# A change to a kernel

A Trainium2 kernel in raw Bass. Each change is traced through the code before it is run; then its result is given, and at the end why.

## The inputs

The reference program's inputs, by name, type and shape:

~~~text
L0_attn_x: float32 [2, 2048, 128]
L0_attn_Wq: float32 [128, 128]
L0_attn_Wk: float32 [128, 128]
L0_attn_Wv: float32 [128, 128]
L0_attn_Wo: float32 [128, 128]
L0_attn_delta: float32 [128]
L0_attn_G1: float32 [128, 64]
L0_attn_G2: float32 [64, 128]
L0_attn_norm_w: float32 [128]
L0_ffn_wqkv: float32 [2, 128, 1536]
L0_ffn_q_scale: float32 [2, 64]
L0_ffn_k_scale: float32 [2, 64]
L0_ffn_wo: float32 [2, 512, 128]
L0_ffn_ln_g: float32 [2, 128]
L0_ffn_ln_b: float32 [2, 128]
L0_ffn_w1: float32 [2, 128, 682]
L0_ffn_b1: float32 [2, 682]
L0_ffn_w2: float32 [2, 341, 128]
L0_ffn_b2: float32 [2, 128]
L0_c: float32 [2, 128]
L0_wmod: float32 [128, 768]
L1_attn_W_A: float32 [16, 128]
L1_attn_W_V: float32 [128, 128]
L1_attn_W_O: float32 [128, 128]
L1_attn_b_O: float32 [128]
L1_ffn_gate_w: float32 [16, 128]
L1_ffn_expert_w: float32 [16, 128, 128]
L1_ffn_expert_b: float32 [16, 128]
L1_c: float32 [2, 128]
L1_wmod: float32 [128, 768]
~~~

## The kernel

This version passes the check below. Parts that the changes do not touch are left out, as marked.

~~~python
from contextlib import ExitStack
import concourse.bass as bass
import numpy as np
from concourse import mybir
F32 = mybir.dt.float32
BF16 = mybir.dt.bfloat16
U32 = mybir.dt.uint32
ALU = mybir.AluOpType
ACT = mybir.ActivationFunctionType
AX_X = mybir.AxisListType.X
P = 128
B, T, E = 2, 2048, 128
# ... lines 13 to 23 left out
DEPTH, WH, WD, WIN = 2, 8, 64, 64
# ... lines 25 to 29 left out
CH, CD = 16, 8
NE = 16
class Steps:
    def __init__(self, sem, *names):
        self.sem, self.names, self.n = sem, names, 0
# ... lines 35 to 46 left out
def pipeline(eng, stages, n=TILES):
    lag = max(k for _, k in stages)
# ... lines 49 to 61 left out
def rows_bc(ap, n):
    return ap.unsqueeze(1).broadcast_to([ap.shape[0], n, ap.shape[1]])
def cols_bc(ap, w):
    return ap.unsqueeze(2).broadcast_to([ap.shape[0], ap.shape[1], w])
def row_tiles(ap):
    return ap.rearrange("b (n p) e -> p (b n) e", p=P)
class Core:
# ... lines 69 to 73 left out
        self.x = sb("x_rows", [P, TILES, E])
# ... lines 75 to 84 left out
    def sem(self, ctx, name):
        return ctx.enter_context(self.nc.semaphore(name))
SA, CA, GA, SB, CB, GB = range(6)
class Signal:
    def __init__(self, sem, nth=0, per_tile=1, every=1):
        self.sem, self.nth, self.per_tile, self.every = sem, nth, per_tile, every
    def wait(self, eng, t):
        if t >= 0:
            eng.wait_ge(self.sem, t // self.every * self.per_tile + self.nth + 1)
# ... lines 94 to 97 left out
        for f, lag in stages:
            if 0 <= s - lag < n + (more if f is longer else 0):
                f(first + s - lag)
class Phase:
    def __init__(self, stages, first, n, between=None, begin=None, longer=None, more=0):
        self.stages, self.first, self.n = stages, first, n
        self.between, self.begin = between or {}, begin
        self.longer, self.more = longer, more
    def step(self, s):
        if s == 0 and self.begin:
            self.begin()
        if s in self.between:
            self.between[s]()
        for f, lag in self.stages:
            if 0 <= s - lag < self.n + (self.more if f is self.longer else 0):
                f(self.first + s - lag)
# ... lines 114 to 120 left out
def linear_attention(c, y, given, ctx):
# ... lines 122 to 163 left out
    sem = lambda name: c.sem(ctx, "la_" + name)
    signal = lambda name, every=1: Signal(sem(name), every=every)
    def in_turn(name, n, every=1):
        s = sem(name)
        return [Signal(s, k, n, every) for k in range(n)]
# ... lines 169 to 206 left out
        x_rows = row_tiles(inp["L0_attn_x"])
# ... lines 208 to 289 left out
        return Phase([(keys, 1), (modulate, 14), (distances, 1)], 0, TILES, begin=begin,
                     between={**{s: early(s) for s in range(1, 13)}, 16: lambda: given.gpsimd(gp)})
    def vector(dve):
# ... lines 293 to 337 left out
        def scaled(t):
# ... lines 339 to 341 left out
            nc.vector.tensor_tensor(qe[:, t % 3, :, :], dec[:, t % 2, 0:Q_SLOTS, :],
                                    rows_bc(q_bank[:, P * (t % 2):P * (t % 2) + P], Q_SLOTS), ALU.mult)\
              .then_inc(v_prod.sem, 1)
        def keep_levels(t):
            p_att.wait(dve, t)
            p_o.wait(dve, t - 3)
            nc.vector.tensor_tensor(attn[:, t % 3, :, :], kept, rows_bc(keep[:, :], GH), ALU.mult)\
              .then_inc(v_m.sem, 1)
        def base_level(t):
            v_m.wait(dve, t)
            nc.vector.copy_predicated(attn[:, t % 3, :, :], rows_bc(masks[:, 0, :], GH), base)\
# ... lines 353 to 362 left out
        def residual(t):
# ... lines 364 to 384 left out
        def begin():
# ... lines 386 to 389 left out
            step(nc.vector.reciprocal(sig4[:, :], ex4[:, :]))
# ... lines 391 to 393 left out
            step(nc.vector.tensor_copy(lhs[:, :, :], cols_bc(silu[:, :], P)))
# ... lines 395 to 428 left out
        return Phase([(y_statistics, 10), (base_level, 4), (clip, 1), (y_shift, 11), (scaled, 3), (residual, 9),
                      (running_sum, 1), (next_statistics, 1), (update, 4), (gated, 4), (query, 1), (keep_levels, 3)], 0, TILES,
                     between=between, begin=begin)
    def scalar(act):
# ... lines 433 to 546 left out
        return Phase([(decays, 3), (next_normalize, 0), (inverse_rms, 6), (exps, 1), (y_normalize, 14), (logs, 1),
                      (h_columns, 0), (squares, 5), (sigmoids, 1), (end_keys, 2), (y_scale, 10), (values, 1)], 0, TILES,
                     longer=values, more=2, between={s: early(s) for s in range(1, 5)}, begin=begin)
    def tensor(pe):
# ... lines 551 to 599 left out
        def scores(t):
# ... lines 601 to 612 left out
            for level, half in enumerate(EXACT):
                for lo in range(0, P, 2 * half):
                    for h in range(GH):
                        m = product(bk[4 + h], hd(h), lo + half, 3 + level, 3 + level, lo, half, lo + half,
                                    half)
# ... lines 618 to 677 left out
        return Phase([(while_waiting, 4), (turn_h, 0), (after_turn, 0), (output, 4), (scores, 3), (values, 1), (after_values, 0),
# ... lines 679 to 719 left out
class AttentionInputs:
# ... lines 721 to 769 left out
    def scale_table(self, dve, k):
        factor = QK_SCALE if k < 2 else 1.0
        self.c.nc.vector.scalar_tensor_tensor(out=self.tabs[:, k, :, :], in0=self.tabs[:, k, :, :], scalar=factor,
                                              in1=rows_bc(self.scales[:, k, :], NT), op0=ALU.mult,
                                              op1=ALU.mult).then_inc(self.pre, 1)
    def stage(self, sp, phase, l, i, n):
        rows, y, half = self.rows, self.y, E // 2
        k = self.staged % self.IN_RING
        self.staged += 1
        sem, last, issued = self.rows_in[k], i + n, self.rows_issued
        if issued[k]:
            sp.wait_ge(sem, issued[k])
        sp.dma_start(rows[:, i:last, 0:half], y[:, i:last, 0:half]).then_inc(sem, 16)
        sp.dma_start(rows[1:P, i:last, half:E], y[0:P - 1, i:last, half:E]).then_inc(sem, 16)
        issued[k] += 32
        j = i + (i % NT == 0)
        if j < last:
            sp.dma_start(rows[0:1, j:last, half:E], y[P - 1:P, j - 1:last - 1, half:E]).then_inc(sem, 16)
# ... lines 788 to 790 left out
def windowed_attention(c, y, given, ctx):
# ... lines 792 to 814 left out
    def in_turn(name, n):
        sem = c.sem(ctx, "wa_" + name)
        return [Signal(sem, k, n) for k in range(n)]
# ... lines 818 to 820 left out
    a_sk, a_sq = in_turn("a_square_kq", 2)
    v_k, v_q = in_turn("v_rotated_kq", 2)
    v_sum, g_ss = signal("v_sum"), signal("g_ss")
    g_k, g_q = signal("g_k"), signal("g_q")
    a_ls, a_rn = in_turn("a_log_inverse", 2)
    g_qs, g_ks = in_turn("g_scaled_qk", 2)
    p_tq, p_tk = in_turn("p_turned_qk", 2)
    a_qT, a_kT = in_turn("a_columns_qk", 2)
    p_sim = signal("p_sim")
    v_nb = in_turn("v_nb", 2)
    a_exp = in_turn("a_exp", 2)
    v_rrs = in_turn("v_rrs", 2)
    g_p = in_turn("g_p", 2)
# ... lines 834 to 839 left out
    def layer(l, meanwhile, between, left):
# ... lines 841 to 877 left out
        def gpsimd(gp):
# ... lines 879 to 886 left out
            def clip(t):
                v_sum.wait(gp, t)
                sums = ss[:, t % 3, :]
                nc.gpsimd.tensor_scalar_max(sums, sums, 1e-24).then_inc(g_ss.sem, 1)
            def scale_q(t):
# ... lines 892 to 894 left out
                nc.gpsimd.tensor_tensor(q, q, cols_bc(rn[:, t % 4, 0:WH], WD), ALU.mult).then_inc(g_qs.sem, 1)
            def scale_k(t):
# ... lines 897 to 899 left out
                nc.gpsimd.tensor_tensor(k, k, cols_bc(rn[:, t % 4, WH:2 * WH], WD), ALU.mult)\
                  .then_inc(g_ks.sem, 1)
            def scale_p(r):
                def f(t):
                    v_rrs[r].wait(gp, t)
                    p = pr[:, t % 2, r, :, :]
                    nc.gpsimd.tensor_tensor(p, p, cols_bc(rrs[:, t % 2, r, :], P), ALU.mult)\
                      .then_inc(g_p[r].sem, 1)
                return f
            return Phase([(scale_q, 2), (scale_p(1), 4), (scale_k, 2), (add_k, 1), (add_q, 1),
                          (scale_p(0), 3), (clip, 1)], first, TILES,
                         between=None if l else {s: lambda f=f: f(gp) for s, f in between.items()})
        def vector(dve):
            def rotate(k, bank, squared, dst, turned, added, done):
                def f(t):
# ... lines 915 to 919 left out
                    nc.vector.tensor_tensor(heads(dst[:, t % 3, :]), src, rows_bc(cos, WH), ALU.mult)
                    added.wait(dve, t - 2)
                    nc.vector.tensor_tensor(halves(heads(cross)), halves(src)[:, :, ::-1, :],
                                            halves(rows_bc(sin, WH)), ALU.mult).then_inc(done.sem, 1)
                return f
            def norms(t):
                a_sq.wait(dve, t)
                g_ss.wait(dve, t - 3)
                nc.vector.tensor_reduce(ss[:, t % 3, :], sq[:, t % 2, :, :].rearrange("p a (h d) -> p (a h) d", d=WD),
                                        AX_X, ALU.add).then_inc(v_sum.sem, 1)
# ... lines 930 to 940 left out
            def reciprocal(r):
                def f(t):
                    a_exp[r].wait(dve, t)
                    nc.vector.reciprocal(rrs[:, t % 2, r, :], rs[:, t % 2, r, :]).then_inc(v_rrs[r].sem, 1)
# ... lines 945 to 949 left out
            def residual(t):
# ... lines 951 to 958 left out
            return Phase([(o_columns, 5), (reciprocal(1), 4), (rotate_k, 1), (row_max(0), 3), (rotate_q, 1),
                          (row_max(1), 3), (residual, 5), (reciprocal(0), 3), (norms, 1)], first, TILES,
                         between={1: tables_ready})
        def scalar(act):
# ... lines 963 to 966 left out
            def square_q(t):
                p_q.wait(act, t)
                v_sum.wait(act, t - 2)
                nc.scalar.activation(sq[:, t % 2, 0, :], qv_bank, ACT.Square).then_inc(a_sq.sem, 1)
            def square_k(t):
                p_k.wait(act, t)
                v_sum.wait(act, t - 2)
# ... lines 974 to 992 left out
            def exps(r):
                def f(t):
# ... lines 995 to 1000 left out
                    e.then_inc(a_exp[r].sem, 1)
# ... lines 1002 to 1009 left out
            return Phase([(k_columns, 3), (exps(1), 4), (square_k, 1), (inverse_norms, 2), (values, 3),
# ... lines 1011 to 1013 left out
        def tensor(pe):
# ... lines 1015 to 1052 left out
            def scores(t):
# ... lines 1054 to 1058 left out
                for r, bank in enumerate(("even", "odd")):
                    first_use(bank, t)
                    a_exp[r].wait(pe, t - 1)
# ... lines 1062 to 1094 left out
            return Phase([(turn_k, 3), (project_k, 1), (project_v, 3), (turn_h, 0), (values, 5), (scores, 3),
                          (turn_p[0], 4), (project_q, 1), (turn_q, 2), (output, 5), (turn_p[1], 4)], first, TILES,
                         begin=lambda: given.wait_layer(pe, l))
        readers = {"qv": a_v, "k": v_k, "p": a_pT[1], "hw": v_y, "turn": a_kT, "even": a_exp[0], "odd": a_exp[1], "o": v_oT}
        return (sync, gpsimd, vector, scalar, tensor), {at_bank[n]: (reader, last) for n, reader in readers.items()}
    return prepare_gpsimd, layer
class ConvolutionRows:
    IN_MLP = TILES // 4 - 3
    def __init__(self, c, y, ctx):
# ... lines 1104 to 1110 left out
        sem = lambda name: c.sem(ctx, "cv_" + name)
        def in_turn(name, n):
            s = sem(name)
            return [Signal(s, k, n) for k in range(n)]
        self.loaded, self.p_w, self.a_w = sem("loaded"), sem("p_w"), sem("a_w")
        self.g_gated, self.g_rstd = Signal(sem("g_gated")), Signal(sem("g_rstd"))
        self.v_x, self.v_st, self.v_mv, self.v_eps = in_turn("v_x_stat", 4)
# ... lines 1118 to 1138 left out
    def gated(self, gp, g):
        c, t = self.c, self.tiles(self.y, g)
        b = 4 * g // NT
        c.nc.gpsimd.tensor_tensor(t, t, rows_bc(c.mod[:, 0, b, GB, :], 4), ALU.mult).then_inc(self.g_gated.sem, 1)
# ... lines 1143 to 1175 left out
def gated_mlp(c, y, given, ctx, conv):
    nc, inp, bk = c.nc, c.inp, c.bank
    sb = c.sb(ctx)
    GT = 4
# ... lines 1180 to 1193 left out
    def in_turn(name, n):
        s = c.sem(ctx, "ml_" + name)
        return [Signal(s, k, n) for k in range(n)]
    v_bn, v_mv = in_turn("v_bn_mv", 2)
    g_eps, g_rstd = in_turn("g_eps_rstd", 2)
    v_hn, p_hn, a_hn = signal("v_hn"), signal("p_hn"), signal("a_hn")
    p_gate, p_up = in_turn("p_gate", CHUNKS), in_turn("p_up", CHUNKS)
    a_gelu, v_mul = in_turn("a_gelu", CHUNKS), in_turn("v_mul", CHUNKS)
# ... lines 1202 to 1221 left out
    def layer(l, left):
# ... lines 1223 to 1229 left out
        def conv_rows(eng, do, lag):
# ... lines 1231 to 1233 left out
            return [] if more else [(f, lag)]
# ... lines 1235 to 1242 left out
        def gpsimd(gp):
# ... lines 1244 to 1255 left out
            return Phase(conv_rows(gp, conv.inverse_std, 6) + [(inverse_std, 0)] +
                         ([] if more else [(conv_gated, 5)]), first, GROUPS)
        def vector(dve):
# ... lines 1259 to 1285 left out
            def residual(g):
# ... lines 1287 to 1296 left out
            return Phase([(residual, 5)] + conv_rows(dve, conv.statistics, 6) +
# ... lines 1298 to 1300 left out
        def scalar(act):
# ... lines 1302 to 1316 left out
            return Phase([(gelu, 3), (hn_columns, 2)] + conv_rows(act, conv.normalized, 6), first, GROUPS,
                         between=between,
                         begin=lambda: wait_layer(act, l))
        def tensor(pe):
# ... lines 1321 to 1355 left out
            return Phase([(up, 3), (turn, 2), (down, 4)], first, GROUPS, begin=lambda: wait_layer(pe, l),
# ... lines 1357 to 1362 left out
def layers_in_one_block(c, y, given, ctx, conv):
# ... lines 1364 to 1393 left out
    with nc.Block() as block:
# ... lines 1395 to 1402 left out
        def _(dve):
            interleaved([program[2](dve) for program in programs], timetable)
        @block.scalar
        def _(act):
            interleaved([program[3](act) for program in programs], timetable)
# ... lines 1408 to 1417 stand in the diff
    SLOTS = 3
    def __init__(self, c, ctx, y, vall, oall, w_in, wT):
        sb = c.sb(ctx)
        self.c, self.y = c, y
        nc = c.nc
        SP, NQ = SPARSE, QUADS_OF_ROWS
# ... lines 1424 to 1430 left out
        self.numbers = sb("ro_numbers", [1, 4 * 16])
        self.top = sb("ro_top", [P, SP, 8])
        self.topi = ctx.enter_context(nc.sbuf_tensor("ro_topi", [P, SP, 8], U32))
        self.topf = sb("ro_topf", [P, SP, 2])
        self.equal = early(256, 2 * SP, NE).rearrange("p (t k) e -> p t k e", k=2)
        self.count = sb("ro_count", [P, SP + 1, NE])
        self.z, self.prob = early(768, SP, NE + 1), early(1024, SP, NE + 1)
# ... lines 1438 to 1456 left out
    def semaphores(self, sem):
        self.g_fixed, self.g_rows = sem("ro_g_fixed"), sem("ro_g_rows")
        self.p_turn, self.a_turn, self.p_gate = sem("ro_p_turn"), sem("ro_a_turn"), sem("ro_p_gate")
        self.v_fixed, self.v_choice, self.a_exp, self.p_rank = (sem("ro_" + n) for n in
                                                                ("v_fixed", "v_choice", "a_exp", "p_rank"))
# ... lines 1462 to 1464 left out
        self.gathered = [sem(f"ro_gathered{j}") for j in range(SPARSE)]
        self.p_quad, self.a_quad, self.p_up, self.v_up = (sem("ro_" + n) for n in ("p_quad", "a_quad", "p_up", "v_up"))
        self.v_sum = sem("ro_v_sum")
        self.all = [self.g_fixed, self.g_rows, self.p_turn, self.a_turn, self.p_gate, self.v_fixed, self.v_choice,
                    self.a_exp, self.p_rank, self.v_place, self.v_meta, self.v_weight, self.zeroed, self.scattered,
                    self.stored, *self.fetched, *self.gathered, self.p_quad, self.a_quad, self.p_up, self.v_up,
                    self.v_sum]
    def taken(self, j, k):
        return self.y[:, 16 + j, :] if k == 0 else self.y[:, j, :]
def experts(c, ctx, out_ap, yw, ro, w_in, wT):
    nc, inp, bk = c.nc, c.inp, c.bank
    GT = 4
    PER_BANK = NE // 4
    ROUNDS_BEFORE = 10
    DENSE = TILES - SPARSE
    tile_of = lambda i: SPARSE + i
    UP_LAG = 2 * GT + 2
# ... lines 1482 to 1486 left out
    iota, eps = sb("ex_iota", [P, NE]), sb("ex_eps", [P, 1])
# ... lines 1488 to 1492 left out
    top, topf, z, prob, chosen, w = (pair("top", 8), pair("topf", 2), pair("z", NE), pair("prob", NE),
                                     pair("chosen", NE), pair("w", NE))
    equal = pair("equal", 2, NE)
    zsum, zrec = pair("zsum"), pair("zrec")
    topi = ctx.enter_context(nc.sbuf_tensor("ex_topi", [P, 2, GT, 8], U32))
    sem = lambda name: c.sem(ctx, "ex_" + name)
    signal = lambda name, every=1: Signal(sem(name), every=every)
    def in_turn(name, n, every=1):
        s = sem(name)
        return [Signal(s, k, n, every) for k in range(n)]
    loaded, stored = sem("loaded"), sem("stored")
    p_set, a_set, v_set, g_set = sem("p_set"), sem("a_set"), sem("v_set"), sem("g_set")
    g_mix, v_bias = sem("g_mix"), sem("v_bias")
    v_st, v_mv = in_turn("v_st_mv", 2, GT)
    v_xb = signal("v_xb", GT)
    a_lx, a_xs = in_turn("a_log_xs", 2, GT)
    a_n, p_h, v_h, p_gate = signal("a_n"), signal("p_h", GT), signal("v_h", GT), signal("p_gate", GT)
    v_max, v_idx, v_z, v_zsum, v_rec = in_turn("v_gating", 5, GT)
    g_float, g_equal, g_chosen, g_masked, g_w = in_turn("g_choice", 5, GT)
    a_exp = signal("a_exp", GT)
    p_up, relu_done = in_turn("p_up", 4), [None] + in_turn("a_relu", 3)
    relu_done[0] = signal("v_relu")
    v_half = in_turn("v_half", 4)
    g_gated, g_x = in_turn("g_gated_x", 2)
    LOADS = 4
    MIXED = 6
# ... lines 1519 to 1524 left out
    scatters = [(j, k) for j in range(SPARSE) for k in range(2)]
    scatter_at = {SCATTER_FROM + s: scatters[SCATTERS_PER * s:SCATTERS_PER * s + SCATTERS_PER]
                  for s in range(-(-len(scatters) // SCATTERS_PER))}
    quads_at = {QUADS_FROM + s: [q for q in range(QUADS_PER * s, QUADS_PER * s + QUADS_PER) if q < NQ]
                for s in range(-(-NQ // QUADS_PER))}
    gather_at = {GATHER_FROM + s: [j for j in range(GATHERS_PER * s, GATHERS_PER * s + GATHERS_PER) if j < SPARSE]
                 for s in range(-(-SPARSE // GATHERS_PER))}
    sum_at = {s + SUM_LAG: tiles for s, tiles in gather_at.items()}
    def order_of_banks():
        order = []
        for s in range(DENSE + UP_LAG):
            quads = quads_at.get(s, [])
            up = [("up", s - UP_LAG, k) if s >= UP_LAG else None for k in range(4)]
# ... lines 1538 to 1542 left out
    def turn_order():
        order = []
        for s in range(DENSE + UP_LAG + 2):
# ... lines 1546 to 1548 left out
            order += [("rows", g)] if last == GT - 1 and 0 <= g < DENSE // GT else []
# ... lines 1550 to 1560 left out
    def up_bank_left(eng, number):
        use = bank_order[number - 6]
        if use[0] == "up":
            relu_done[use[2]].wait(eng, use[1])
# ... lines 1565 to 1582 left out
    def by_group(f):
        def g(t):
            if t % GT == GT - 1:
                f(t // GT)
        return g
    class Sync:
        def load(sp):
# ... lines 1590 to 1592 left out
            sp.dma_start(iota[...], inp["expert_numbers"]).then_inc(loaded, 16)
        def zero(sp, zeros):
            rows = ro.hs.rearrange("(r p) e -> p r e", p=zeros.shape[0])
            sp.dma_start(rows, rows_bc(zeros[:, :], rows.shape[1])).then_inc(ro.zeroed, 16)
        def routed(sp):
            weights_ready(sp, 0)
            sp.wait_ge(ro.v_meta, META_DONE)
            sp.wait_ge(ro.scattered, 16 * 2 * SPARSE)
# ... lines 1601 to 1618 left out
        def store(sp):
            outs = row_tiles(out_ap)
            last = max(sum_at)
            for s in range(UP_LAG + 2, max(DENSE + UP_LAG + 2, last + 1)):
                if s - UP_LAG - 2 < DENSE:
                    g_x.wait(sp, s - UP_LAG - 2)
                    t = tile_of(s - UP_LAG - 2)
                    sp.dma_start(outs[:, t, :], c.x[:, t, :]).then_inc(stored, 16)
                for j in sum_at.get(s, []):
                    sp.wait_ge(ro.v_sum, 2 * j + 2)
                    sp.dma_start(outs[:, j, :], c.x[:, j, :]).then_inc(stored, 16)
            sp.wait_ge(stored, 16 * TILES)
    class Gpsimd:
        def fill(gp):
            nc.gpsimd.memset(eps[...], LN_EPS).then_inc(g_set, 1)
            nc.gpsimd.memset(rows[:, :, 0:1], 1.0).then_inc(g_set, 1)
        def mixing(gp):
            nc.gpsimd.tensor_copy(pick[...], c.ident[:, :]).then_inc(g_mix, 1)
# ... lines 1637 to 1643 left out
        def fixed(gp):
            nc.gpsimd.memset(ro.ones[...], 1.0).then_inc(ro.g_fixed, 1)
            nc.gpsimd.memset(ro.count[:, SPARSE, :], 0.0).then_inc(ro.g_fixed, 1)
# ... lines 1647 to 1650 left out
            nc.gpsimd.tensor_scalar(ro.threshold[...], iota[...], float(P), None, ALU.mult).then_inc(ro.g_fixed, 1)
            for k in range(4):
                nc.gpsimd.tensor_scalar(ro.numbers[:, 16 * k:16 * k + 16], iota[0:1, :], float(16 * k), None, ALU.add)\
                  .then_inc(ro.g_fixed, 1)
        def routed_rows(gp, turned):
            gp.wait_ge(turned, SGROUPS)
            nc.gpsimd.memset(ro.y[:, 0:SPARSE, 0:1], 1.0).then_inc(ro.g_rows, 1)
            for t in range(SPARSE):
# ... lines 1659 to 1661 left out
        def phase(gp):
            def residual(i):
# ... lines 1664 to 1669 left out
            def scatter(s):
# ... lines 1671 to 1677 left out
            def gather(s):
                for j in gather_at.get(s, []):
                    if j == 0:
                        gp.wait_ge(ro.stored, 16 * NQ)
                    for k in range(2):
                        nc.gpsimd.indirect_dma_start(
                            out=ro.taken(j, k), out_offset=None, in_=ro.ys,
                            in_offset=bass.IndirectOffsetOnAxis(ap=ro.pos[:, j, k:k + 1], axis=0))\
                          .then_inc(ro.gathered[j], 16)
            step_from = lambda f, first: (lambda n: f(n + first), first)
            def floats(g):
                v_idx.wait(gp, GT * g)
                nc.gpsimd.tensor_copy(topf[:, g % 2], topi[:, g % 2, :, 0:2]).then_inc(g_float.sem, 1)
            def numbers_equal(g):
                g_float.wait(gp, GT * g)
                for i in range(GT):
                    for k in range(2):
                        m = nc.gpsimd.tensor_scalar(equal[:, g % 2, i, k, :], iota[:, :], topf[:, g % 2, i, k:k + 1],
                                                    None, ALU.is_equal)
                m.then_inc(g_equal.sem, 1)
            def either(g):
                g_equal.wait(gp, GT * g)
                e = equal[:, g % 2]
                nc.gpsimd.tensor_tensor(chosen[:, g % 2], e[:, :, 0, :], e[:, :, 1, :], ALU.add)\
                  .then_inc(g_chosen.sem, 1)
            def masked(g):
                g_chosen.wait(gp, GT * g)
                a_exp.wait(gp, GT * g)
                nc.gpsimd.tensor_tensor(chosen[:, g % 2], chosen[:, g % 2], prob[:, g % 2], ALU.mult)\
                  .then_inc(g_masked.sem, 1)
            def weights(g):
                g_masked.wait(gp, GT * g)
                v_rec.wait(gp, GT * g)
                for k in (0, 3):
                    relu_done[k].wait(gp, GT * (g - 2) + GT - 1)
                nc.gpsimd.tensor_tensor(w[:, g % 2], chosen[:, g % 2], cols_bc(zrec[:, g % 2], NE), ALU.mult)\
                  .then_inc(g_w.sem, 1)
            of = lambda f, lag: (by_group(f), lag)
            return Phase([of(floats, 5), of(numbers_equal, 5), of(either, 5), of(masked, 6), of(weights, 6),
                          (residual, UP_LAG + 2), step_from(scatter, SCATTER_FROM), step_from(gather, UP_LAG + 2)],
                         0, DENSE)
    class Vector:
        def take(dve, r):
            to, source = set_columns(r)
            dve.wait_ge(p_set, r + 1)
            nc.vector.tensor_copy(to, source).then_inc(v_set, 1)
        def add_bias(dve, b):
            for r in (8 + 4 * b, 9 + 4 * b):
                set_done(dve, r)
# ... lines 1727 to 1742 left out
        def fixed(dve):
            dve.wait_ge(loaded, 16 * LOADS)
            nc.vector.tensor_tensor(ro.tri[...], cols_bc(iota[:, :], NE), rows_bc(iota[:, :], NE), ALU.is_gt)\
              .then_inc(ro.v_fixed, 1)
        def choose(dve, logits):
            dve.wait_ge(ro.p_gate, 1)
            dve.nop(nofuse=True)
            for t in range(SPARSE):
# ... lines 1751 to 1754 left out
            for t in range(SPARSE):
                m = nc.vector.max_index(ro.topi[:, t, :], ro.top[:, t, :], logits[:, t, :])
            m.then_inc(ro.v_choice, 1)
        def mark(dve, logits):
            dve.wait_ge(ro.v_choice, 2)
            nc.vector.tensor_copy(ro.topf[...], ro.topi[:, :, 0:2]).then_inc(ro.v_choice, 1)
            nc.vector.tensor_tensor(ro.z[:, :, 0:NE], logits, cols_bc(ro.top[:, :, 0], NE), ALU.subtract)\
              .then_inc(ro.v_choice, 1)
            dve.wait_ge(ro.v_choice, 3)
            nc.vector.tensor_tensor(ro.equal[...].rearrange("p t k e -> p (t k) e"), rows_bc(iota[:, :], 2 * SPARSE),
                                    cols_bc(ro.topf[...].rearrange("p t k -> p (t k)"), NE), ALU.is_equal)\
# ... lines 1766 to 1769 left out
            nc.vector.tensor_tensor(ro.count[:, 0:SPARSE, :], ro.equal[:, :, 0, :], ro.equal[:, :, 1, :], ALU.add)\
              .then_inc(ro.v_choice, 1)
        def place(dve, rank):
# ... lines 1773 to 1775 left out
            nc.vector.tensor_tensor(ro.over[...], cols_bc(rank[:, SPARSE, :], SPARSE),
                                    rows_bc(ro.threshold[:, 0:SPARSE], NE), ALU.is_gt).then_inc(ro.v_place, 1)
# ... lines 1778 to 1780 left out
            nc.vector.tensor_tensor(ro.ahead[...], ro.tri[...], rows_bc(ro.tiles[:, :], NE), ALU.mult)\
# ... lines 1782 to 1785 left out
            nc.vector.scalar_tensor_tensor(out=ro.place[...], in0=rows_bc(ro.base[:, :], SPARSE), scalar=float(P),
                                           in1=rank[:, 0:SPARSE, :], op0=ALU.mult, op1=ALU.add)\
              .then_inc(ro.v_place, 1)
            dve.wait_ge(ro.v_place, 5)
            nc.vector.tensor_tensor(ro.mine[...], ro.equal[...],
                                    ro.place[...].unsqueeze(2).broadcast_to([P, SPARSE, 2, NE]), ALU.mult)\
# ... lines 1792 to 1798 left out
        def columns_of_weights(dve):
# ... lines 1800 to 1802 left out
            nc.vector.tensor_tensor(ro.past[...], cols_bc(ro.numbers[:, 0:4 * NQ], NE), rows_bc(ro.end[:, :], 4 * NQ),
# ... lines 1804 to 1811 left out
        def two_weights(dve):
            dve.wait_ge(ro.a_exp, 1)
            nc.vector.tensor_reduce(ro.zsum[...], ro.prob[:, :, 0:NE], AX_X, ALU.add).then_inc(ro.v_weight, 1)
            dve.wait_ge(ro.v_weight, 1)
            nc.vector.reciprocal(ro.w[:, 0, :], ro.zsum[...]).then_inc(ro.v_weight, 1)
            dve.wait_ge(ro.v_weight, 2)
            nc.vector.tensor_tensor(ro.w[:, 1, :], ro.prob[:, :, NE], ro.w[:, 0, :], ALU.mult).then_inc(ro.v_weight, 1)
        def sums(dve, s):
            for k in range(2):
                for j in sum_at.get(s, []):
# ... lines 1822 to 1824 left out
                    if k:
                        dve.wait_ge(ro.v_sum, 2 * GATHERS_PER * (j // GATHERS_PER) + j % GATHERS_PER + 1)
                    nc.vector.scalar_tensor_tensor(out=x, in0=ro.taken(j, k), scalar=ro.w[:, k, j:j + 1], in1=x,
                                                   op0=ALU.mult, op1=ALU.add).then_inc(ro.v_sum, 1)
        def last_sums(dve):
            for s in sorted(sum_at):
                if s >= DENSE + UP_LAG + 2:
                    Vector.sums(dve, s)
        def phase(dve, between):
            def routed_up(n):
                def f(s):
                    for q in quads_at.get(s, [])[n:n + 1]:
                        dve.wait_ge(ro.p_up, q + 1)
                        gain = c.mod[:, 1, 0, GB, :]
                        nc.vector.scalar_tensor_tensor(
                            out=ro.out_rows[q], in0=bank_of("quad", q).rearrange("p (i f) -> p i f", f=E), scalar=0.0,
                            in1=rows_bc(gain, 4), op0=ALU.max, op1=ALU.mult).then_inc(ro.v_up, 1)
                return f
            step_from = lambda f, first: (lambda n: f(n + first), first)
            def columns(g):
# ... lines 1845 to 1847 left out
            def top_values(g):
                p_gate.wait(dve, GT * g)
                dve.nop(nofuse=True)
                for i in range(GT):
                    m = nc.vector.max(top[:, g % 2, i, :], logits(g)[:, i, :])
                m.then_inc(v_max.sem, 1)
            def indices(g):
                v_max.wait(dve, GT * g)
                g_float.wait(dve, GT * (g - 2))
                dve.nop(nofuse=True)
                for i in range(GT):
                    m = nc.vector.max_index(topi[:, g % 2, i, :], top[:, g % 2, i, :], logits(g)[:, i, :])
                m.then_inc(v_idx.sem, 1)
            def below_top(g):
                a_exp.wait(dve, GT * (g - 2))
                nc.vector.tensor_tensor(z[:, g % 2], logits(g), cols_bc(top[:, g % 2, :, 0], NE), ALU.subtract)\
                  .then_inc(v_z.sem, 1)
            def z_sum(g):
                a_exp.wait(dve, GT * g)
                nc.vector.tensor_reduce(zsum[:, g % 2], prob[:, g % 2], AX_X, ALU.add).then_inc(v_zsum.sem, 1)
            def reciprocal(g):
                v_zsum.wait(dve, GT * g)
                g_w.wait(dve, GT * (g - 2))
                nc.vector.reciprocal(zrec[:, g % 2], zsum[:, g % 2]).then_inc(v_rec.sem, 1)
            def relu(t):
                g_w.wait(dve, t)
                v_half[3].wait(dve, t - 2)
                p_up[0].wait(dve, t)
                nc.vector.scalar_tensor_tensor(
                    out=yw[:, t % 2, 0:PER_BANK, :], in0=bank_of("up", t, 0).rearrange("p (e f) -> p e f", f=E),
                    scalar=0.0, in1=cols_bc(w[:, t // GT % 2, t % GT, 0:PER_BANK], E), op0=ALU.max, op1=ALU.mult)\
                  .then_inc(relu_done[0].sem, 1)
            def halve(k):
                def f(t):
                    n = NE >> (k + 1)
                    y = yw[:, t % 2]
                    if k == 0:
                        relu_done[0].wait(dve, t)
                        relu_done[3].wait(dve, t)
                    else:
                        v_half[k - 1].wait(dve, t)
                    if k == 3:
                        g_x.wait(dve, t - RING)
                    to = total[:, t % RING, :].unsqueeze(1) if k == 3 else y[:, 0:n, :]
                    nc.vector.tensor_tensor(to, y[:, 0:n, :], y[:, n:2 * n, :], ALU.add).then_inc(v_half[k].sem, 1)
                return f
            half = [(halve(k), UP_LAG + 1) for k in range(4)]
            of = lambda f, lag: (by_group(f), lag)
            return Phase([(relu, UP_LAG), of(z_sum, 6), half[0], step_from(routed_up(0), UP_LAG), of(columns, 2),
                          of(top_values, 4), of(reciprocal, 6), half[1], of(indices, 4), half[2], of(below_top, 4),
                          half[3], step_from(routed_up(1), UP_LAG),
                          step_from(lambda s: Vector.sums(dve, s), UP_LAG + 2)], 0, DENSE, between)
    class Scalar:
        def take(act, r):
            to, source = set_columns(r)
            act.wait_ge(p_set, r + 1)
            nc.scalar.activation(to, source, ACT.Copy).then_inc(a_set, 1)
        def constants_ready(act):
            act.wait_ge(g_set, 2)
# ... lines 1907 to 1915 left out
        def routed_exp(act):
            act.wait_ge(ro.v_choice, 6)
            nc.scalar.activation(ro.prob[...].rearrange("p t e -> p (t e)"), ro.z[...].rearrange("p t e -> p (t e)"),
                                 ACT.Exp).then_inc(ro.a_exp, 1)
        def phase(act, between):
# ... lines 1921 to 1928 left out
            step_from = lambda f, first: (lambda n: f(n + first), first)
            def normalize(i):
                t = tile_of(i)
                v_xb.wait(act, t)
                p_h.wait(act, i - 2 * GT)
                nc.scalar.activation(rows[:, i % (2 * GT), 1:P], c.x[:, t, 1:P], ACT.Identity, scale=xs[:, t:t + 1],
                                     bias=xb[:, t:t + 1]).then_inc(a_n.sem, 1)
            def gate_exp(g):
                v_z.wait(act, GT * g)
                g_masked.wait(act, GT * (g - 2))
                v_zsum.wait(act, GT * (g - 2))
                nc.scalar.activation(prob[:, g % 2].rearrange("p i e -> p (i e)"),
                                     z[:, g % 2].rearrange("p i e -> p (i e)"), ACT.Exp).then_inc(a_exp.sem, 1)
            def relu(k):
                def f(t):
                    g_w.wait(act, t)
                    v_half[3].wait(act, t - 2)
                    p_up[k].wait(act, t)
                    for j in range(PER_BANK):
                        e = PER_BANK * k + j
                        m = nc.scalar.activation(yw[:, t % 2, e, :], bank_of("up", t, k)[:, P * j:P * j + P],
                                                 ACT.Relu, scale=w[:, t // GT % 2, t % GT, e:e + 1])
                    m.then_inc(relu_done[k].sem, 1)
                return f
            return Phase([step_from(routed_turn(0), UP_LAG), (relu(1), UP_LAG), (by_group(gate_exp), 5),
                          (relu(2), UP_LAG), step_from(routed_turn(1), UP_LAG), (normalize, 0), (relu(3), UP_LAG)],
                         0, DENSE, between)
    class Tensor:
# ... lines 1957 to 1985 left out
        def routed_gate(pe, logits):
            pe.wait_ge(ro.a_turn, SGROUPS)
            for t in range(SPARSE):
# ... lines 1989 to 1991 left out
        def ranks(pe, rank):
# ... lines 1993 to 1997 left out
            for t in range(SPARSE):
                m = nc.tensor.matmul(rank[:, t + 1:, :], ro.ones[:, :], rows_bc(ro.count[:, t, :], SPARSE - t),
                                     start=False, stop=t == SPARSE - 1, skip_group_check=True)
            m.then_inc(ro.p_rank, 1)
        def phase(pe, banks_left):
# ... lines 2003 to 2023 left out
            step_from = lambda f, first: (lambda n: f(n + first), first)
# ... lines 2025 to 2034 left out
            def gate(g):
                v_h.wait(pe, GT * g)
                v_z.wait(pe, GT * (g - 2))
# ... lines 2038 to 2057 left out
            return Phase([(by_group(gate), 4), (up(0), UP_LAG), step_from(quad_turn(0), UP_LAG), (up(1), UP_LAG),
                          step_from(quad_up(0), UP_LAG), (by_group(turn), 2), (up(2), UP_LAG),
                          step_from(quad_turn(1), UP_LAG), (up(3), UP_LAG), step_from(quad_up(1), UP_LAG)], 0, DENSE)
    return Sync, Gpsimd, Vector, Scalar, Tensor
def convolution_and_experts(c, y, out_ap, conv):
    nc, inp, bk = c.nc, c.inp, c.bank
    ROWS = B * CH
    SIDES, HALF = 2, P // 2
# ... lines 2066 to 2068 left out
    EARLY, EX_STEPS = NT - SPARSE - 2, TILES - SPARSE + 12
    SET_BEFORE, SET_ROUNDS = 10, 14
    GT = 4
    PARTS = ((0, 8), (8, 16), (16, BLOCKS))
    SPLIT = BLOCKS // 2
    SHORT = HALF // 2
    GROUPS = TILES // GT
    PER_B = NT // GT
    with ExitStack() as ctx:
# ... lines 2078 to 2083 left out
        zmax, zneg, zsum, zrec = (sb(f"cv_{n}", [CH, B]) for n in ("zmax", "zneg", "zsum", "zrec"))
# ... lines 2085 to 2091 left out
        ro = Routed(c, ctx, y, vall, oall, w_in, wT)
        on_sync, on_gpsimd, on_vector, on_scalar, on_tensor = experts(
            c, ctx, out_ap, shared[...].rearrange("p b (n e) -> p b n e", e=E), ro, w_in, wT)
        sem = lambda name: c.sem(ctx, "cv_" + name)
        g_zero, g_bias, g_w = sem("g_zero"), sem("g_bias"), sem("g_w")
# ... lines 2097 to 2111 left out
        logits = bk[7][:, 0:SPARSE * NE].rearrange("p (t e) -> p t e", e=NE)
        rank = bk[7][:, 256:256 + (SPARSE + 1) * NE].rearrange("p (t e) -> p t e", e=NE)
# ... lines 2114 to 2132 left out
        with nc.Block() as block:
            @block.sync
            def _(sp):
                def fetch(s):
                    b, q = divmod(s, QUADS)
                    for r, (lo, hi) in enumerate(PARTS):
                        if s >= 2:
                            sp.wait_ge(p_used, parts_done(s - 2, r))
                        columns = HALF * (hi - lo) + SHORT
                        for a in range(SIDES):
                            head = b * CH + SIDES * q + a
                            row = bass.AP(tensor=zpad.tensor, offset=head * (P + T) + HALF + 1 + HALF * lo,
                                          ap=[[1, SHORT], [CH // SIDES * (P + T), SIDES], [1, columns]])
# ... lines 2146 to 2159 left out
            def _(gp):
# ... lines 2161 to 2171 left out
                nc.gpsimd.tensor_tensor(wog[...], rows_bc(conv.woT[:, :], B), c.mod[:, 1, :, GA, :], ALU.mult)\
                  .then_inc(g_w, 1)
                nc.gpsimd.tensor_tensor(bog[...], rows_bc(conv.bo[:, :], B), c.mod[:, 1, :, GA, :], ALU.mult)\
                  .then_inc(g_w, 1)
                on_gpsimd.mixing(gp)
                on_gpsimd.fixed(gp)
                gp.wait_ge(g_w, 2)
                for g in range(GROUPS):
# ... lines 2180 to 2183 left out
                    nc.gpsimd.tensor_tensor(t, t, rows_bc(bog[:, batch(g), :], GT), ALU.add).then_inc(g_bias, 1)
# ... lines 2185 to 2189 left out
            def _(dve):
# ... lines 2191 to 2203 left out
                def probabilities(b):
                    dve.wait_ge(a_zexp, b + 1)
                    nc.vector.reciprocal(zrec[:, b:b + 1], zsum[:, b:b + 1]).then_inc(v_rec_prob, 1)
                    dve.wait_ge(v_rec_prob, 2 * b + 1)
                    nc.vector.tensor_scalar(zs[:, b, :], zs[:, b, :], zrec[:, b:b + 1], None, ALU.mult)\
# ... lines 2209 to 2221 left out
                def residual(g):
# ... lines 2223 to 2247 left out
                for s in range(STEPS + 1):
# ... lines 2249 to 2259 left out
                    if s == QUADS + 1:
                        for g in range(2):
                            residual(g)
# ... lines 2263 to 2265 left out
                    if s == QUADS + 2:
                        on_vector.shift(dve, 1)
                        for g in range(2, PER_B):
                            residual(g)
# ... lines 2270 to 2282 left out
                for k, g in enumerate(range(PER_B, GROUPS)):
# ... lines 2284 to 2286 left out
                    residual(g)
# ... lines 2288 to 2293 left out
            def _(pe):
# ... lines 2295 to 2323 left out
                def convolve_part(s, u, r):
# ... lines 2325 to 2328 left out
                    for i in range(hi - lo):
                        lag = lo + i
                        for a in range(SIDES):
                            for k in range(SIDES):
                                mm = nc.tensor.matmul(conv_bank[u][a][side(k), CD * lag:CD * BLOCKS]
                                                      .rearrange("p (n d) -> p n d", d=CD),
                                                      toep[u][r][side(a), k, HALF * i:HALF * i + HALF],
                                                      vnow[side(a), u, k, 0:BLOCKS - lag, :], start=lag == 0,
                                                      stop=lag == BLOCKS - 1, skip_group_check=True)
# ... lines 2338 to 2369 left out
                pe.wait_ge(g_w, 2)
# ... lines 2371 to 2520 left out
def adaln_program(nc, inp, out):
    with ExitStack() as ctx:
        ctx.enter_context(nc.allow_non_contiguous_dma(reason="weight vectors as columns"))
# ... lines 2524 to 2531 left out
def shape_constants():
# ... lines 2533 to 2543 left out
    own, before, none = np.where(k <= q, 0.0, NEG), np.where(k >= q, 0.0, NEG), np.full((WIN, WIN), NEG)
# ... lines 2545 to 2548 left out
    half = np.arange(0, WD, 2, dtype=f32)
    t = np.arange(T, dtype=f32)
    freq = t[:, None] * (f32(1) / np.power(f32(10000), half / f32(WD)))[None, :]
    base = ((half + f32(0.4 * WD)) / f32(1.4 * WD)).astype(np.float64)
# ... lines 2553 to 2579 left out
~~~

## The check

Each version is built for the chip and then run in the instruction-level simulator with its race detector on. The run must end, and the outputs must be finite and agree with the reference within bounds. A version can fail by a data race, a semaphore race, a deadlock, NaN or inf, wrong values, a read of memory that it has not written, or a refusal by the build. The simulator fills memory that was never written with NaN and refuses most reads of bytes that still belong to an earlier tile.

## Change 1, to the kernel above

~~~diff
--- before.py
+++ after.py
@@ -1408,10 +1408,10 @@
         @block.tensor
         def _(pe):
             interleaved([program[4](pe) for program in programs], timetable)
-SPARSE = 8
+SPARSE = 12
 SCATTER_FROM, SCATTERS_PER = 10, 4
-QUADS_FROM, QUADS_PER = 16, 2
-GATHER_FROM, GATHERS_PER, SUM_LAG = 20, 1, 2
+QUADS_FROM, QUADS_PER = 17, 2
+GATHER_FROM, GATHERS_PER, SUM_LAG = 22, 2, 2
 SGROUPS = SPARSE // 4
 QUADS_OF_ROWS = -(-(2 * SPARSE + NE - 1) // 4)
 class Routed:
~~~

### Trace

1. The diff, line by line.
- `SPARSE = 12` (was 8): resizes the `ro_*` buffers, `logits` and `rank` in `bk[7]`, `scatters`, `ro.gathered`, `tile_of`, `DENSE`, `EARLY`, `EX_STEPS`.
- `QUADS_FROM = 17`: shifts `quads_at` and the bank order.
- `GATHER_FROM, GATHERS_PER, SUM_LAG = 22, 2, 2`: changes `gather_at` and `sum_at`, hence the loops of `gather`, `sums` and `store`.
- `SGROUPS` becomes 3. `QUADS_OF_ROWS` becomes ceil(39/4) = 10 (was 8).

2. Does `bk[7]` still hold both views? `logits` takes columns 0 to 12·16 = 192. `rank` takes 256 to 256 + 13·16 = 464. A bank holds 512 fp32, so both fit and stay disjoint.

3. Do the fixed-size operands reach? `ro.numbers` is [1, 64] and `ro.numbers[:, 0:4 * NQ]` needs 40. `ro.threshold[:, 0:SPARSE]` needs 12; the threshold is made from `iota`, 16 wide. In the `early` area, `equal` covers 256 to 256 + 24·16 = 640, `z` 768 to 768 + 12·17 = 972, and `prob` starts at 1024. The printed three do not touch. Other `early` users are left out, so an occupant of 512 to 640 cannot be excluded or asserted.

4. Do the rows of `taken` collide with each other? k = 0 gives rows 16 to 27 and k = 1 gives rows 0 to 11 of 32, so they do not. The placement of `out_rows` and of the gather's source is left out.

5. Do the step tables fall inside the phase ranges? DENSE = 20 and UP_LAG = 10. There are 24 scatters, four per step, in steps 10 to 15; `step_from(scatter, SCATTER_FROM)` runs 10 to 29. Ten quads, two per step, take 17 to 21; `routed_up` runs 10 to 29. Twelve gathers, two per step, take 22 to 27; `gather` runs 12 to 31. `sum_at` is 24 to 29, and `sums` runs 12 to 31. Every entry is visited, and `last_sums` has nothing left. `store` goes to max(32, 30), so it visits all of them too.

6. Does `EARLY` = 16 − 12 − 2 = 2 break the early steps? It is still positive, but its use is left out. The DVE loop does `residual` for groups 0 and 1 at `QUADS + 1` and groups 2 and 3 at `QUADS + 2`; the sparse tiles now include group 2. Whether the PE or ACT waits on group 2 too soon is in unseen lines; no cycle can be shown.

7. The order inside `sums` with two tiles per step: the outer loop is `for k in range(2)`, the inner `for j in sum_at.get(s, [])`. At s = 24 the tiles are 0 and 1, and the increments of `ro.v_sum` are: (k0, j0) gives 1, (k0, j1) gives 2, (k1, j0) gives 3, (k1, j1) gives 4. The k = 1 wait is `2 * GATHERS_PER * (j // GATHERS_PER) + j % GATHERS_PER + 1`: for j0 it is 1, for j1 it is 2. Both name their own k = 0 sum. At s = 26 (tiles 4, 5) the values are 9 to 12 with waits 9 and 10; at s = 29 (tiles 10, 11) 21 to 24 with waits 21 and 22. The vector side is consistent.

8. Does `store` wait for the second sum? Its line is `sp.wait_ge(ro.v_sum, 2 * j + 2)`. For j = 0 that is 2, reached by (k0, j1), while (k1, j0) only comes at 3. So `sp.dma_start(outs[:, j, :], c.x[:, j, :])` may read `c.x[:, 0, :]` while the k = 1 `scalar_tensor_tensor` still writes `x`. For j = 4 the wait is 10 and the last write is 11; for j = 10, 22 against 23. Odd j: 4, 12, 24, all right. With one gather per step the order was k0, k1 per tile, so 2j + 2 was exact.

9. Could another wait close it? In the same pass `g_x.wait(sp, s - UP_LAG - 2)` at s = 24 waits for dense tile 12. Its `halve(3)` is issued by DVE at step 23, and at step 24 `sums` stands last in the vector list. Nothing there is behind the k = 1 sum. The queue's earlier waits concern lower counts. The Trainium skill's overview states that engines run in parallel and synchronize only through semaphores, so the DMA read and the DVE write are unordered, for six even tiles.

10. Weighing. The six unordered pairs on `c.x` are structural, independent of schedule, and a race detector sees them whatever the timing. A deadlock from the moved groups or an overlap in the left-out `early` layout is possible, but no printed line shows either. The forecast is a data race between the output DMA of the even sparse tiles and their second weighted sum.

Verdict before the run: it fails with a data race (chance of passing: 5 in 100).

### Result

The version failed with a data race.

~~~text
RaceCondition: Single-core race (core 0)
READ(x_rows) without proper synchronization with prior op WRITE(x_rows) which is DVE instruction #2788, but this READ is only synchronized with DVE instructions through #2787. The current op is SDMA packets on HWDGE queue of SP (qSPDynamicHW) engines 0,1,2,3,4,5,6,7,8,9,10,11,12,13,14,15 (#421 on engine 0).
Prior Instruction I-19302 : DVE TensorScalarPtr wait:S[ro_v_sum]>=1 out=[dt.float32@x_rows_set:[[4096, 128], [1, 128]]] in=[dt.float32@y_rows_set:[[4096, 128], [1, 128]], dt.float32@ro_w_set+12:[[24, 128], [1, 1]], dt.float32@x_rows_set:[[4096, 128], [1, 128]]] op0=AluOpType.mult reverse0=False op1=AluOpType.add reverse1=False apply_transpose=False is_tensor_scalar_addr=False is_scalar_tensor_tensor=True is_tensor_tensor_scan=False negate_second_output=False  update:S[ro_v_sum]++1
Current Instruction I-18125 :  SP DMACopy wait:S[ro_v_sum]>=2 out=[dt.float32@out_0_dram_set:[[128, 128], [1, 128]]] in=[dt.float32@x_rows_set:[[4096, 128], [1, 128]]] queue=qSPDynamicHW mode=Copy oob_is_err=True cce_op=AluOpType.bypass single_packet=False ant_dge_precooked=True  update:S[ex_stored]+=16
~~~

## Trying a fix

Steps 7 and 8 found this fault: the message's DVE write waits for `ro_v_sum` at 1, so it is the k = 1 sum of tile 0, counted 3; SP's read waits for 2. The repair is `store` waiting for each tile's second sum, keeping two gathers per step.

~~~diff
--- before.py
+++ after.py
@@ -1626,5 +1626,5 @@
                     sp.dma_start(outs[:, t, :], c.x[:, t, :]).then_inc(stored, 16)
                 for j in sum_at.get(s, []):
-                    sp.wait_ge(ro.v_sum, 2 * j + 2)
+                    sp.wait_ge(ro.v_sum, 2 * GATHERS_PER * (j // GATHERS_PER) + GATHERS_PER + j % GATHERS_PER + 1)
                     sp.dma_start(outs[:, j, :], c.x[:, j, :]).then_inc(stored, 16)
             sp.wait_ge(stored, 16 * TILES)
~~~

The new waits are 3 and 4 for tiles 0 and 1, 11 and 12 for tiles 4 and 5, 23 and 24 for tiles 10 and 11, each the count of that tile's k = 1 sum. The total of 24 is reached, so no wait starves. Both steps' groups are full, since 12 is even. What remains is a second fault in left-out lines that this race hid; that is less likely than a pass. Chance of passing: 86 in 100.

The patched version passed the check.

The pass confirms that the old wait was the fault and that no second one lay behind it under the check; the patched version was not run on a chip. The patch cures the fault: each wait is its tile's own k = 1 count. It gives up no part of the change. "Both steps' groups are full" miscounts: there are six gather steps, each with two tiles.

## Why change 1 failed

The rule that decides: where a wait alone orders a read behind writes, its count must be one that is reached only after the last of those writes has completed. Before the change, one gather per step made the order k0, k1 per tile, so `2 * j + 2` was that tile's last count. The overview page says engines synchronize only through semaphores, so a chip could store a row tile lacking its second expert's term; not run on a chip.

The trace in hindsight. The forecast before the run was right. Step 8 decided it, with step 7 supplying the order; recounted, both agree with the code. Step 9's claim that no other wait closes the gap is borne out by the message for tile 0, the only pair that it names.

Steps 3, 4 and 6 rested partly on left-out lines: other `early` users, the placement of `out_rows`, and the use of `EARLY`. The patched version differs from the failing one in the wait alone and passes, so under this check none of these doubts was a second fault; nothing is settled for a chip.

To carry over. When a change alters the order of the increments of a shared counter, as here by grouping several tiles under an outer pass over k, recount every wait on that counter, on every engine including the storing queue: a formula written for the old order may be met by another tile's increment.
